# A change to a kernel

A Trainium2 kernel in raw Bass. Each change is traced through the code before it is run; then its result is given, and at the end why.

## The inputs

From the reference program:

~~~python
kernel_name = 'mk_hybrid_d2_jaxref_r8_ca6d5e'
~~~

The reference program's inputs, by name, type and shape:

~~~text
L0_attn_a_X: float32 [16, 256, 128]
L0_attn_a_W_q: float32 [128, 256]
L0_attn_a_W_k: float32 [128, 256]
L0_attn_a_W_v: float32 [128, 256]
L0_attn_a_W_o: float32 [256, 128]
L0_attn_a_lambda_q1: float32 [8, 16]
L0_attn_a_lambda_k1: float32 [8, 16]
L0_attn_a_lambda_q2: float32 [8, 16]
L0_attn_a_lambda_k2: float32 [8, 16]
L0_attn_a_rms_scale: float32 [32]
L0_attn_b_Wq: float32 [128, 128]
L0_attn_b_Wk: float32 [128, 128]
L0_attn_b_Wv: float32 [128, 128]
L0_attn_b_Wo: float32 [128, 128]
L0_ffn_gate_w: float32 [128, 8]
L0_ffn_gate_b: float32 [8]
L0_ffn_sh_w1: float32 [128, 512]
L0_ffn_sh_b1: float32 [512]
L0_ffn_sh_w2: float32 [512, 128]
L0_ffn_sh_b2: float32 [128]
L0_ffn_ew1: float32 [8, 128, 512]
L0_ffn_eb1: float32 [8, 512]
L0_ffn_ew2: float32 [8, 512, 128]
L0_ffn_eb2: float32 [8, 128]
L1_attn_a_Wq: float32 [128, 128]
L1_attn_a_bq: float32 [128]
L1_attn_a_Wk: float32 [128, 128]
L1_attn_a_bk: float32 [128]
L1_attn_a_Wv: float32 [128, 128]
L1_attn_a_bv: float32 [128]
L1_attn_b_gamma1: float32 [128]
L1_attn_b_W_in: float32 [384, 128]
L1_attn_b_conv_w: float32 [192, 1, 4]
L1_attn_b_conv_b: float32 [192]
L1_attn_b_W_gates: float32 [384, 192]
L1_attn_b_b_gates: float32 [384]
L1_attn_b_forget_base: float32 [192]
L1_attn_b_W_out: float32 [128, 192]
L1_attn_b_gamma2: float32 [128]
L1_attn_b_W_grow: float32 [512, 128]
L1_attn_b_W_shrink: float32 [128, 256]
L1_ffn_norm1_w: float32 [128]
L1_ffn_norm2_w: float32 [128]
L1_ffn_wq: float32 [128, 128]
L1_ffn_wk: float32 [128, 128]
L1_ffn_wv: float32 [128, 128]
L1_ffn_wo: float32 [128, 128]
L1_ffn_router_w: float32 [128, 8]
L1_ffn_sh_gate: float32 [128, 256]
L1_ffn_sh_up: float32 [128, 256]
L1_ffn_sh_down: float32 [256, 128]
L1_ffn_e_gate: float32 [8, 128, 256]
L1_ffn_e_up: float32 [8, 128, 256]
L1_ffn_e_down: float32 [8, 256, 128]
~~~

## The kernel

This version passes the check below. Parts that the changes do not touch are left out, as marked.

~~~python
from contextlib import ExitStack
import concourse.bass as bass
from concourse import mybir
F32 = mybir.dt.float32
F32R = mybir.dt.float32r
BF16 = mybir.dt.bfloat16
ALU = mybir.AluOpType
ACT = mybir.ActivationFunctionType
AX = mybir.AxisListType.X
P = 128
D = 128
SEQ = 256
NSEQ = 16
TPS = SEQ // P
BLK = 512
TPB = BLK // P
NBLK = NSEQ * SEQ // BLK
# ... lines 18 to 72 left out
def expert_stage(nc, tag, kind, G, w):
# ... lines 74 to 143 left out
    with nc.Block() as block:
# ... lines 145 to 157 left out
        def _(pool):
# ... lines 159 to 195 left out
            with pool.Fori(0, NBLK // 2) as i:
# ... lines 197 to 206 left out
            accumulate(NBLK - 1, E, 1)
        @block.scalar
        def _(act):
# ... lines 210 to 232 left out
            with act.Fori(0, NBLK // 2) as i:
# ... lines 234 to 254 left out
        def _(dve):
# ... lines 256 to 302 left out
            def route1(b, first=1, last=13):
                if first == 1:
# ... lines 305 to 315 left out
                if first <= 5 and last >= 8:
# ... lines 317 to 392 left out
            with dve.Fori(0, NBLK // 2) as i:
# ... lines 394 to 442 left out
            combine(NBLK - 1, E, 1)
            finish(NBLK)
        @block.tensor
        def _(pe):
            pe.wait_ge(started, 1)
            def product(out, pairs, first=True, last=True):
                for k, (sh, sl, mh, ml) in enumerate(pairs):
                    pe.matmul(out, sh, mh, start=first and k == 0, stop=False)
# ... lines 451 to 469 left out
            def first(b, n, q):
# ... lines 471 to 507 left out
            for n in range(LAG):
                first(0, n, 0)
# ... lines 510 to 512 left out
            with pe.Fori(0, NBLK // 2) as i:
                for p in range(2):
                    b = i * 2 + p
                    for n in range(U):
                        e, c = divmod(n, CH)
                        if n + LAG < U:
                            first(b, n + LAG, p)
                        else:
                            first(b + 1, n + LAG - U, 1 - p)
# ... lines 522 to 536 left out
            finish(NBLK, 1)
# ... lines 538 to 588 left out
def load_swiglu_experts(nc, tag, G, a):
    parts = []
    for e in range(E + 1):
        wg, wu, wd = [a[f"L1_ffn_sh_{n}"] if e == 0 else a[f"L1_ffn_e_{n}"][e - 1] for n in ("gate", "up", "down")]
# ... lines 593 to 600 left out
def attention_stage(nc, tag, kind, G, w):
# ... lines 602 to 689 left out
    before = ["T"] + QK + ["V", "T1"]
# ... lines 691 to 701 left out
    with nc.Block() as block:
        @block.sync
        def _(sp):
# ... lines 705 to 724 left out
            with sp.Fori(0, NSEQ // 2) as i:
# ... lines 726 to 732 left out
        def _(pool):
# ... lines 734 to 801 left out
            with pool.Fori(0, NSEQ) as b:
# ... lines 803 to 817 left out
        def _(act):
# ... lines 819 to 859 left out
            with act.Fori(0, NSEQ // 2) as i:
# ... lines 861 to 884 left out
        def _(dve):
# ... lines 886 to 1053 left out
            with dve.Fori(0, NSEQ // 2) as i:
# ... lines 1055 to 1086 left out
        def _(pe):
# ... lines 1088 to 1201 left out
            with pe.Fori(0, NSEQ // 2) as i:
# ... lines 1203 to 1241 left out
def single_head_stage(nc, tag, G, w):
# ... lines 1243 to 1264 left out
    with nc.Block() as block:
# ... lines 1266 to 1273 left out
        def _(pool):
# ... lines 1275 to 1283 left out
            with pool.Fori(1, NSEQ + 1) as b:
                root(b)
        @block.scalar
        def _(act):
# ... lines 1288 to 1315 left out
            with act.Fori(0, NSEQ // 2 - 1) as i:
# ... lines 1317 to 1321 left out
        def _(dve):
# ... lines 1323 to 1373 left out
            with dve.Fori(0, NSEQ // 2 - 1) as i:
# ... lines 1375 to 1379 left out
        def _(pe):
# ... lines 1381 to 1423 left out
            with pe.Fori(0, NSEQ // 2 - 1) as i:
# ... lines 1425 to 1432 left out
def recurrence_in_stage(nc, tag, G, w):
# ... lines 1434 to 1450 left out
    with nc.Block() as block:
# ... lines 1452 to 1456 left out
        def _(pool):
# ... lines 1458 to 1470 left out
            with pool.Fori(1, NBLK) as b:
                root(b)
        @block.scalar
        def _(act):
            with act.Fori(0, NBLK) as b:
# ... lines 1476 to 1480 left out
        def _(dve):
# ... lines 1482 to 1524 left out
            with dve.Fori(0, NBLK // 2 - 2) as i:
                for p in range(2):
                    step(i * 2 + p, p)
            for k in range(4):
                step(NBLK - 4 + k, k % 2, 3 - k)
        @block.tensor
        def _(pe):
# ... lines 1532 to 1537 left out
            def project(b, q, first, full):
                for k in (first, first + 1):
# ... lines 1540 to 1550 left out
            with pe.Fori(0, NBLK // 2 - 1) as i:
                for p in range(2):
                    step(i * 2 + p, p)
            for p in range(2):
                step(NBLK - 2 + p, p, p == 0)
    st.close()
def recurrence_stage(nc, tag, G, w):
# ... lines 1558 to 1569 left out
    be, xg, hh, gh = [sb(n, [HC, 2, BLK]) for n in ("be", "xg", "hh", "gh")]
    credit = sb("credit", [HC, 8])
    gb = [st.bank(f"{tag}_g{k}") for k in range(4)]
    yb = st.bank(f"{tag}_y")
    w_in, prep, ca_step, tap_step, vc_ready, g_psum, gates_ready, al_ready = [sem(n) for n in ("w_in", "prep", "ca_step", "tap_step", "vc_ready", "g_psum", "gates_ready", "al_ready")]
    sq_ready, be_ready, xi_ready, xg_ready, h_ready, gh_ready, y_psum, y_done = [sem(n) for n in ("sq_ready", "be_ready", "xi_ready", "xg_ready", "h_ready", "gh_ready", "y_psum", "y_done")]
    with nc.Block() as block:
        @block.sync
        def _(sp):
            sp.dma_start(wg[:, :, :], w["W_gates"].rearrange("(c p) g -> p c g", p=HC)).then_inc(w_in, 16)
            sp.dma_start(wout[:, :, :], w["W_out"].rearrange("(c p) d -> p c d", p=HC)).then_inc(w_in, 16)
            sp.dma_start(cw[:, :, :], w["conv_w"].rearrange("(c p) a k -> p c (a k)", p=HC)).then_inc(w_in, 16)
            for dst, src in ((cb, "conv_b"), (bg, "b_gates"), (fb, "forget_base")):
                sp.dma_start(dst[:, :], w[src].rearrange("(c p) -> p c", p=HC), allow_slow_non_contiguous=True).then_inc(w_in, 16)
        @block.gpsimd
        def _(pool):
            with pool.Fori(0, NBLK) as b:
                pool.wait_ge(h_ready, b + 1)
                pool.wait_ge(y_psum, b + 1)
                pool.tensor_tensor(gh[:, :, :], hh[:, :, :], GB[:, b, :, :], ALU.mult).then_inc(gh_ready, 1)
        @block.scalar
        def _(act):
            act.wait_ge(prep, 1)
            act.activation(sp_[:, 0:2], fb[:, :], ACT.Abs).then_inc(prep, 1)
            act.wait_ge(prep, 2)
            act.activation(sp_[:, 2:4], sp_[:, 0:2], ACT.Exp, scale=-1.0).then_inc(prep, 1)
            act.wait_ge(prep, 3)
            act.activation(sp_[:, 0:2], sp_[:, 2:4], ACT.Ln, bias=one[:, :]).then_inc(prep, 1)
            act.wait_ge(ca_step, 3)
            def decay(b, q, first=False):
                act.wait_ge(g_psum, b + 1)
                act.wait_ge(xi_ready, b + 1)
                for k in range(4):
                    last = act.activation(gates[:, k, :], gb[k][0:HC, :], ACT.Tanh, scale=0.5, bias=hbg[:, k:k + 1])
                last.then_inc(gates_ready, 1)
                act.wait_ge(gates_ready, b + 2)
                if not first:
                    act.wait_ge(h_ready, b - 1)
                for c in range(2):
                    last = act.activation(al[q][:, c, :], gates[:, c, :], ACT.Exp, scale=ca[:, c:c + 1], bias=ca[:, c:c + 1])
                last.then_inc(al_ready, 1)
                act.wait_ge(al_ready, b + 1)
                act.wait_ge(xg_ready, b + 1)
                act.activation(be[:, :, :], al[q][:, :, :], ACT.Square).then_inc(sq_ready, 1)
                act.wait_ge(sq_ready, b + 1)
                act.activation(be[:, :, :], be[:, :, :], ACT.Sqrt, scale=-0.25, bias=quarter[:, :]).then_inc(be_ready, 1)
            decay(0, 0, first=True)
            decay(1, 1, first=True)
            with act.Fori(1, NBLK // 2) as i:
                for p in range(2):
                    decay(i * 2 + p, p)
        @block.vector
        def _(dve):
            for k, s in enumerate((xi_ready, xg_ready, gates_ready, y_psum, y_done)):
                dve.memset(credit[:, k:k + 1], 0.0).then_inc(s, 1)
            dve.memset(one[:, :], 1.0)
            dve.memset(quarter[:, :], 0.25 * (1.0 + 1e-6))
            dve.wait_ge(w_in, 96)
            dve.tensor_scalar(hbg[:, :], bg[:, :], 0.5, None, ALU.mult).then_inc(prep, 1)
            dve.wait_ge(prep, 4)
            dve.tensor_scalar(ca[:, :], fb[:, :], 0.0, None, ALU.max).then_inc(ca_step, 1)
            dve.wait_ge(ca_step, 1)
            dve.tensor_tensor(ca[:, :], ca[:, :], sp_[:, 0:2], ALU.add).then_inc(ca_step, 1)
            dve.wait_ge(ca_step, 2)
            dve.tensor_scalar(ca[:, :], ca[:, :], -8.0 / 2, None, ALU.mult).then_inc(ca_step, 1)
            def conv(b, q, earlier=2):
                ch = Chain(dve, tap_step, b * (CONV - 1))
                if earlier >= 1:
                    dve.wait_ge(vc_ready, b)
                if earlier >= 2:
                    dve.wait_ge(g_psum, b - 1)
                out = taps[:, :, :].rearrange("p c (s t) -> p c s t", s=2)
                for c in range(2):
                    last = dve.tensor_scalar(out[:, c, :, :], VB[:, b, c, :, 0:SEQ], cw[:, c, 0:1], cb[:, c:c + 1], ALU.mult, ALU.add)
                ch(last)
                for k in range(1, CONV):
                    dst = (vc[q] if k == CONV - 1 else taps)[:, :, :].rearrange("p c (s t) -> p c s t", s=2)
                    for c in range(2):
                        last = dve.scalar_tensor_tensor(dst[:, c, :, :], VB[:, b, c, :, k:k + SEQ], cw[:, c, k:k + 1], out[:, c, :, :], ALU.mult, ALU.add)
                    if k < CONV - 1:
                        ch(last)
                last.then_inc(vc_ready, 1)
            def scan(b, q, first=False):
                dve.wait_ge(gates_ready, b + 2)
                dve.scalar_tensor_tensor(xg[:, :, :], gates[:, 2:4, :], one[:, :], vc[q][:, :, :], ALU.add, ALU.mult).then_inc(xi_ready, 1)
                dve.wait_ge(xi_ready, b + 2)
                dve.wait_ge(be_ready, b + 1)
                dve.tensor_tensor(xg[:, :, :], xg[:, :, :], be[:, :, :], ALU.mult).then_inc(xg_ready, 1)
                dve.wait_ge(xg_ready, b + 2)
                if not first:
                    dve.wait_ge(h_ready, b)
                    dve.wait_ge(gh_ready, b)
                for c in range(2):
                    for s in range(2):
                        cols = slice(s * SEQ, (s + 1) * SEQ)
                        last = dve.tensor_tensor_scan(hh[:, c, cols], al[q][:, c, cols], xg[:, c, cols], 0.0, ALU.mult, ALU.add)
                last.then_inc(h_ready, 1)
            def add(b):
                dve.wait_ge(y_psum, b + 2)
                dve.tensor_tensor(YB[:, b + 1, :, :], YB[:, b + 1, :, :], yb[:, :].rearrange("p (t d) -> p t d", d=D), ALU.add).then_inc(y_done, 1)
# ... lines 1670 to 1683 stand in the diff
            pe.wait_ge(w_in, 96)
            def gate(b, q):
                pe.wait_ge(vc_ready, b + 1)
                pe.wait_ge(gates_ready, b + 1)
                for k in range(4):
                    for c in range(2):
                        last = pe.matmul(gb[k][0:HC, :], wg[:, c, k * HC:(k + 1) * HC], vc[q][:, c, :], start=c == 0, stop=c == 1)
                last.then_inc(g_psum, 1)
            def project(b):
                pe.wait_ge(gh_ready, b + 1)
                pe.wait_ge(y_done, b + 1)
                for t in range(TPB):
                    for c in range(2):
# ... lines 1697 to 1707 stand in the diff
def gated_mlp_stage(nc, tag, G, w):
    X, Y, ident = G["X"], G["Y"], G["ident"]
    XB = X[:, :, :].rearrange("p (b t) d -> p b t d", t=TPB)
    YB = Y[:, :, :].rearrange("p (b t) d -> p b t d", t=TPB)
    st = Stage(nc)
    sb, sem = (lambda n, s, d=F32: st.sb(f"{tag}_{n}", s, d)), (lambda n: st.sem(f"{tag}_{n}"))
    spare, credit = sb("spare", [P, 1]), sb("credit", [P, 2])
    stats, mv, half = sb("stats", [P, TPB, 6]), sb("mv", [P, TPB, 2]), sb("half", [P, TPB])
    rs, r2, r3 = [sb(n, [P, TPB]) for n in ("rs", "r2", "r3")]
    xn, xT = sb("xn", [P, TPB, D]), sb("xT", [P, BLK])
    wgr, wsh, g2 = sb("wgr", [D, 4 * P]), sb("wsh", [P, 2, D]), sb("g2", [P, 1])
    gt, mm = sb("gt", [P, 2, BLK]), sb("mm", [P, 2, BLK])
    xb, ob = st.bank(f"{tag}_xb"), st.bank(f"{tag}_ob")
    ub = [st.bank(f"{tag}_u{k}") for k in range(4)]
    w_in, half_set, stat_step, mv_ready, pool_chain, rstd_ready, xn_ready, x_added = [sem(n) for n in ("w_in", "half_set", "stat_step", "mv_ready", "pool_chain", "rstd_ready", "xn_ready", "x_added")]
    xT_psum, xT_ready, gate_psum, v_psum, gate_ready, m_ready, o_psum, x_done = [sem(n) for n in ("xT_psum", "xT_ready", "gate_psum", "v_psum", "gate_ready", "m_ready", "o_psum", "x_done")]
    with nc.Block() as block:
        @block.sync
        def _(sp):
            sp.dma_start(wgr[:, :], w["W_grow"]).then_inc(w_in, 16)
            sp.dma_start(wsh[:, :, :], w["W_shrink"].rearrange("(c p) d -> p c d", p=P)).then_inc(w_in, 16)
            sp.dma_start(g2[:, :], w["gamma2"].rearrange("(p a) -> p a", a=1)).then_inc(w_in, 16)
        @block.gpsimd
        def _(pool):
            pool.memset(half[:, :], -0.5).then_inc(half_set, 1)
            pool.wait_ge(half_set, 1)
            def root(b):
                pool.wait_ge(mv_ready, b + 1)
                ch = Chain(pool, pool_chain, b * 2)
                ch(pool.tensor_tensor(r2[:, :], mv[:, :, 0], mv[:, :, 0], ALU.mult))
                ch(pool.tensor_tensor(r3[:, :], r2[:, :], mv[:, :, 1], ALU.add))
                pool.tensor_tensor(rs[:, :], r3[:, :], half[:, :], ALU.pow).then_inc(rstd_ready, 1)
                pool.tensor_tensor(XB[:, b + 1, :, :], XB[:, b + 1, :, :], YB[:, b + 1, :, :], ALU.add).then_inc(x_added, 1)
            root(0)
            with pool.Fori(1, NBLK) as b:
                root(b)
        @block.scalar
        def _(act):
            with act.Fori(0, NBLK) as b:
                act.wait_ge(gate_psum, b + 1)
                act.wait_ge(m_ready, b + 1)
                for c in range(2):
                    last = act.activation(gt[:, c, :], ub[c][:, :], ACT.Gelu)
                last.then_inc(gate_ready, 1)
        @block.vector
        def _(dve):
            def stat(b):
                for t in range(TPB):
                    last = dve.bn_stats(stats[:, t, :], YB[:, b + 1, t, :])
                last.then_inc(stat_step, 1)
                dve.wait_ge(stat_step, b + 1)
                dve.memset(spare[:, :], 0.0)
                for t in range(TPB):
                    last = dve.bn_aggr(mv[:, t, :], stats[:, t, :])
                last.then_inc(mv_ready, 1)
            def norm(b):
                dve.wait_ge(rstd_ready, b + 1)
                for t in range(TPB):
                    last = dve.tensor_scalar(xn[:, t, :], YB[:, b + 1, t, :], rs[:, t:t + 1], None, ALU.mult)
                last.then_inc(xn_ready, 1)
            def gate(b):
                dve.wait_ge(gate_ready, b + 1)
                dve.wait_ge(v_psum, b + 1)
                for c in range(2):
                    last = dve.tensor_tensor(mm[:, c, :], gt[:, c, :], ub[2 + c][:, :], ALU.mult)
                last.then_inc(m_ready, 1)
            def add(b):
                dve.wait_ge(o_psum, b + 1)
                dve.wait_ge(x_added, b + 1)
                dve.tensor_tensor(XB[:, b + 1, :, :], XB[:, b + 1, :, :], ob[:, :].rearrange("p (t d) -> p t d", d=D), ALU.add).then_inc(x_done, 1)
            def take(b):
                dve.wait_ge(xT_psum, b + 1)
                dve.tensor_scalar(xT[:, :], xb[:, :], g2[:, :], None, ALU.mult).then_inc(xT_ready, 1)
            for k, s in enumerate((m_ready, x_done)):
                dve.memset(credit[:, k:k + 1], 0.0).then_inc(s, 1)
            stat(0)
            norm(0)
            stat(1)
            dve.wait_ge(w_in, 48)
            take(0)
# ... lines 1788 to 1790 left out
            def step(b, ahead=3):
                gate(b)
# ... lines 1793 to 1799 left out
            with dve.Fori(0, NBLK - 3) as b:
                step(b)
            for k in range(3):
                step(NBLK - 3 + k, 2 - k)
        @block.tensor
        def _(pe):
# ... lines 1806 to 1810 left out
            def gates(b, first=False):
                pe.wait_ge(xT_ready, b + 1)
                if not first:
# ... lines 1814 to 1830 left out
            gates(0, first=True)
            values(0)
            turn(1)
            with pe.Fori(0, NBLK - 2) as b:
# ... lines 1835 to 1838 left out
            gates(NBLK - 1)
            shrink(NBLK - 2)
            values(NBLK - 1)
            shrink(NBLK - 1)
# ... lines 1843 to 1888 left out
~~~

## The check

Each version is built for the chip and then run in the instruction-level simulator with its race detector on. The run must end, and the outputs must be finite and agree with the reference within bounds. A version can fail by a data race, a semaphore race, a deadlock, NaN or inf, wrong values, a read of memory that it has not written, or a refusal by the build. The simulator fills memory that was never written with NaN and refuses most reads of bytes that still belong to an earlier tile.

## Change 1, to the kernel above

~~~diff
--- before.py
+++ after.py
@@ -1670,14 +1670,19 @@
             conv(0, 0, earlier=0)
             conv(1, 1, earlier=1)
             scan(0, 0, first=True)
-            with dve.Fori(0, NBLK // 2 - 1) as i:
+            conv(2, 0)
+            scan(1, 1)
+            with dve.Fori(0, NBLK // 2 - 2) as i:
                 for p in range(2):
-                    b = i * 2 + p
-                    conv(b + 2, p)
-                    add(b)
-                    scan(b + 1, 1 - p)
+                    b = i * 2 + 1 + p
+                    conv(b + 2, 1 - p)
+                    add(b - 1)
+                    scan(b + 1, p)
+            conv(NBLK - 1, 1)
+            for b in (NBLK - 3, NBLK - 2):
+                add(b - 1)
+                scan(b + 1, (b + 1) % 2)
             add(NBLK - 2)
-            scan(NBLK - 1, 1)
             add(NBLK - 1)
         @block.tensor
         def _(pe):
@@ -1697,11 +1702,11 @@
                         last = pe.matmul(yb[:, t * D:(t + 1) * D], gh[:, c, t * P:(t + 1) * P], wout[:, c, :], start=c == 0, stop=c == 1)
                 last.then_inc(y_psum, 1)
             gate(0, 0)
+            gate(1, 1)
             with pe.Fori(0, NBLK // 2 - 1) as i:
                 for p in range(2):
-                    gate(i * 2 + p + 1, 1 - p)
+                    gate(i * 2 + p + 2, p)
                     project(i * 2 + p)
-            gate(NBLK - 1, 1)
             project(NBLK - 2)
             project(NBLK - 1)
     st.close()
~~~

### Trace

1. The hunks.
- Vector hunk: `conv(2, 0)` and `scan(1, 1)` are peeled. The loop has two trips with `b = i * 2 + 1 + p`, each doing `conv(b + 2, 1 - p)`, `add(b - 1)`, `scan(b + 1, p)`. The tail is `conv(NBLK - 1, 1)`, two add/scan pairs, then two adds. It touches `taps`, `vc`, `xg`, `hh`, `al`, `yb`, `YB` and the semaphores of those functions.
- Tensor hunk: `gate(1, 1)` is peeled, the loop runs `gate(i * 2 + p + 2, p)` and then `project(i * 2 + p)`, and the trailing gate is removed. It touches the `gb` banks, `yb`, `vc`, `gh`, `g_psum` and `y_psum`.

2. Counts. NBLK = 16*256/512 = 8.
- The vector order is conv0, conv1, scan0, conv2, scan1. The loop follows: b=1 conv(3,1) add0 scan(2,0); b=2 conv(4,0) add1 scan(3,1); b=3 conv(5,1) add2 scan(4,0); b=4 conv(6,0) add3 scan(5,1). The tail is conv(7,1), add4, scan(6,0), add5, scan(7,1), add6, add7.
- Every block appears once in each function, and every parity equals b % 2.
- Tensor order: gate0, gate1, then gate2 project0 up to gate7 project5, then project6, project7. Loop trip p=0 names even gates with q=0, so the parities match.

3. Can the start deadlock?
- `conv(2, 0)` needs `vc_ready` 2 and `g_psum` 1, which is gate0. gate0 needs `vc_ready` 1 and the `gates_ready` credit.
- gate1 needs `vc_ready` 2 and `gates_ready` 2, which is decay(0). decay(0) needs `g_psum` 1 and the `xi_ready` credit.
- scan(1) needs `gates_ready` 3, which is decay(1), fed by gate1 and by `xi_ready` 2 from scan(0). It needs `be_ready` 2, which needs `xg_ready` 2 from scan(0).
- It also needs `gh_ready` 1. GpSimd produces that from `h_ready` 1 and the `y_psum` credit, without project0, so the start completes.

4. Does a middle trip close a cycle? Take b=3.
- conv(5) waits `g_psum` 4, which is gate3, issued before project1. add(1) has already been met by project1, so gate3 is done.
- add(2) waits `y_psum` 4, which is project2, issued behind gate4. gate4 needs `vc_ready` 5 (conv4, earlier) and `gates_ready` 5, which is decay(3). decay(3) needs gate3 and `xi_ready` 4, which scan(2) gives. project2 needs `gh_ready` 3 and `y_done` 3; the latter is the credit plus add0 and add1.
- gh(2) needs scan(2) and project1, both earlier.
- scan(4) waits `gh_ready` 4. gh(3) needs `h_ready` 4 from scan(3) and `y_psum` 4 from project2. It waits `gates_ready` 6 from decay(4), fed by gate4 and `xi_ready` 5. All of these precede it.

5. The last trips.
- conv(7) waits `g_psum` 6, gate5. add(3) waited for project3, which stands behind gate5.
- add(4) waits project4 behind gate6. gate6 needs conv6 and decay(5) (`gates_ready` 7), fed by gate5 and scan(4)'s `xi_ready`.
- add(5) waits project5 behind gate7. gate7 needs conv7, printed before it, and decay(6), fed by `xi_ready` 7 from scan(5).
- scan(7) needs decay(7), then gh(6), whose `y_psum` 7 is project5. add6 and add7 follow project6 and project7. No wait is short.

6. Are the PSUM banks held apart? gate(b+2) writes all four `gb` banks after `pe.wait_ge(gates_ready, b + 1)` evaluated at b+2, so the count b+3 means the tanh reads of block b+1 are finished. For `yb`, project(b) waits `y_done` b+1, the credit plus adds 0 to b-1. add(b) reads after `y_psum` b+2. Running gates one further ahead leaves both guards exact.

7. `vc`, `taps`, `hh`, `gh`.
- conv(b+2) rewrites `vc[q]` after `g_psum` b+1 (gate b) and after scan(b), whose own `xi_ready` wait ended that read.
- `taps` is guarded by `vc_ready`. `tap_step` advances once per link from b*(CONV-1), in unchanged conv order; the Chain body is left out.
- `hh` is guarded by `gh_ready`, and `gh` by `y_psum`.
- `al[q]` is guarded by `h_ready`, and `be` by `xg_ready`; both waits count scans, whose order is unchanged.

8. Does `xg` lose a guard? scan(b) ends with `tensor_tensor_scan` reading `xg`; scan(b+1) begins by writing `xg`. The wait on `h_ready` stands after that write.
- Before the change, add(b) stood between, and its wait for project(b) implied `h_ready` b+1.
- Now add(b-1) stands there and implies only scan(b-1).
- Through the loop, conv(b+2) still lies between. Its chained waits on later VectorE instructions come after scan(b) in the FIFO.
- Between scan(6) and scan(7) there is only add(5). Its `y_psum` 7 is project5, reached through gh(5). scan(7)'s `gates_ready` 9 needs gate7 and `xi_ready` 8, which is scan(6)'s first operation and not its scan. No semaphore count therefore proves that scan(6)'s reads of `xg` are over.

9. Is that pair ordered otherwise? Both instructions are VectorE, and the read is the earlier one. The Trainium skill's PSUM page calls the VectorE queue strict FIFO. Its VectorE page says that the next operation normally starts only once the pipe empties; a next operation that is not held can start earlier.
- The hazard which that page measured is the reverse one, a later read seeing stale data. Here the later instruction writes, and add(5) separates the two in the same queue.
- The earlier instruction consumes its inputs in order before add(5), let alone before the write behind it. No stale value can arise.
- What stays open is whether the race detector asks for a semaphore for a same-engine read followed by a write. `dve.wait_ge(vc_ready, b)` in conv guards exactly such a pair on `taps`, so a wait there was at least thought prudent.

10. Are same-engine results waited for? scan(b) reads `vc[q]` from conv(b) after `gates_ready` b+2, which passes through gate(b) and `vc_ready` b+1. In scan(1), `xg` in place waits `xi_ready` 3, and the scans wait `xg_ready` 3. The waits travel with the functions, so the peeled calls carry them.

11. Legality. No instruction, operand or shape is new. `YB[:, b + 1]` with b-1 passed covers blocks 0 to 3 in the loop, and the tail uses integers. Nothing is allocated.

12. Weighing. Counts, parities, banks and the wait graph all close. The riskiest access is scan(7)'s write of `xg` behind scan(6)'s reads. It rests on VectorE queue order alone, since `dve.wait_ge(h_ready, b)` comes after it. As a read followed by a write in one FIFO it should hold, so the forecast is a pass. A data race reported on `xg` in the tail is the main alternative.

Verdict before the run: it passes the check (chance of passing: 57 in 100).

### Result

The version failed with a data race.

~~~text
RaceCondition: Single-core race (core 0)
WRITE(RR_xg) without proper synchronization with prior op READ(RR_xg) which is DVE instruction #5191, but this WRITE is only synchronized with DVE instructions through #5190.
Prior Instruction I-14859 : DVE TensorScalarPtr wait:S[RR_gh_ready]>=6 out=[dt.float32@RR_hh_set:[[1024, 96], [1, 256]]] in=[dt.float32@RR_al0_set:[[1024, 96], [1, 256]], 0, dt.float32@RR_xg_set:[[1024, 96], [1, 256]]] op0=AluOpType.mult reverse0=False op1=AluOpType.add reverse1=False apply_transpose=False is_tensor_scalar_addr=False is_scalar_tensor_tensor=True is_tensor_tensor_scan=True negate_second_output=False 
Current Instruction I-14866 : DVE TensorScalarPtr wait:S[RR_gates_ready]>=9 out=[dt.float32@RR_xg_set:[[1024, 96], [1, 1024]]] in=[dt.float32@RR_gates_set+1024:[[2048, 96], [1, 1024]], dt.float32@RR_one_set:[[1, 96], [1, 1]], dt.float32@RR_vc1_set:[[1024, 96], [1, 1024]]] op0=AluOpType.add reverse0=False op1=AluOpType.mult reverse1=False apply_transpose=False is_tensor_scalar_addr=False is_scalar_tensor_tensor=True is_tensor_tensor_scan=False negate_second_output=False  update:S[RR_xi_ready]++1
~~~

## Trying a fix

Step 8 found this. DVE #5191, with `RR_gh_ready` 6 and `RR_al0_set`, is in scan(6); I-14866, with `RR_gates_ready` 9 and `RR_vc1_set`, opens scan(7). The `h_ready` wait must precede the `xg` write in `scan`, covering every order of calls.

~~~diff
--- before.py
+++ after.py
@@ -1652,4 +1652,6 @@
             def scan(b, q, first=False):
                 dve.wait_ge(gates_ready, b + 2)
+                if not first:
+                    dve.wait_ge(h_ready, b)
                 dve.scalar_tensor_tensor(xg[:, :, :], gates[:, 2:4, :], one[:, :], vc[q][:, :, :], ALU.add, ALU.mult).then_inc(xi_ready, 1)
                 dve.wait_ge(xi_ready, b + 2)
@@ -1658,5 +1660,4 @@
                 dve.wait_ge(xg_ready, b + 2)
                 if not first:
-                    dve.wait_ge(h_ready, b)
                     dve.wait_ge(gh_ready, b)
                 for c in range(2):
~~~

Scans 0 to b-1 give `h_ready` exactly b, so the moved wait proves that scan(6) has read `xg` before scan(7) writes it. All those increments stand earlier in the VectorE queue, so no cycle arises and no count changes. The wait still precedes the scans. The remaining risk is a second race which the first hid; the printed guards of `vc`, `gates`, `be`, `al` and `yb` recount correctly, so a pass is likely. Chance of passing: 92 in 100.

The patched version passed the check.

The pass confirms that placing the `h_ready` wait before the first write of `xg` removes the reported race; the patched version was not run on a chip. It cures the fault and keeps the new order of calls whole, moving one wait and adding none. What it gives up is any start of scan(b)'s first operation before scan(b - 1) has completed. The printed lines show no second place to mend.

## Why change 1 failed

The deciding rule comes from the message: under this check, VectorE program order does not order a write after an earlier read of the same bytes. The write needs a wait that covers the read.

Before the change, add(b) stood between scan(b) and scan(b + 1). Its wait for project(b) led through gh(b) to `h_ready` b+1, so the late place of the `h_ready` wait did no harm. After it, only add(5) stands between scan(6) and scan(7), and its wait proves no scan later than scan(5).

The Trainium skill calls the queue strict FIFO, yet lets an instruction that is not held start early; its measured hazard is read-after-write. Harm on a chip is unclear (not run).

The trace in hindsight. Step 9 went wrong. Step 8 had the exact pair and said that no semaphore count proves scan(6)'s reads are over. Step 9 then answered it with "No stale value can arise", taking in-order reading on one engine as enough. It left open whether the detector asks for a semaphore, and step 12 still forecast a pass.

The forecast assumed that the detector credits VectorE queue order. The printed code argued against it: `dve.wait_ge(vc_ready, b)` in conv, which step 9 itself cited, makes VectorE wait for its own earlier reads of `taps` before rewriting them. The check also runs a race detector, so a pair without a semaphore path had to be ranked as a likely failure.

"No stale value can arise" was also too strong about the chip. The measurement that step 9 cited is of the other direction, so it does not support that sentence.

Steps 6 and 8 hold, and the patched version passed with the order and parities that step 2 counted.

To carry over. When a reordering moves an operation whose wait had indirectly proved an earlier same-engine read finished, recount each buffer rewrite, in the loop as well as in the peeled start and tail. Under this check, VectorE queue order did not replace a semaphore path for a write after a read.
